# A change to a kernel

A Trainium2 kernel in raw Bass. Each change is traced through the code before it is run; then its result is given, and at the end why.

## The inputs

The reference program's inputs, by name, type and shape:

~~~text
x: float32 [8, 128, 256]
ctx_2048: float32 [8, 128, 256]
mask_BxS2_bf1: bool [8, 128]
L0_xattn_Wq: float32 [256, 256]
L0_xattn_bq: float32 [256]
L0_xattn_Wkv: float32 [256, 512]
L0_xattn_bkv: float32 [512]
L0_xattn_Wp: float32 [256, 256]
L0_xattn_bp: float32 [256]
L0_ffn_gate_w: float32 [8, 256]
L0_ffn_gate_proj_w: float32 [8, 176, 256]
L0_ffn_up_proj_w: float32 [8, 176, 256]
L0_ffn_down_proj_w: float32 [8, 256, 176]
L0_ffn_shared_gate_proj_w: float32 [704, 256]
L0_ffn_shared_up_proj_w: float32 [704, 256]
L0_ffn_shared_down_proj_w: float32 [256, 704]
L0_ffn_shared_expert_gate_w: float32 [1, 256]
L1_ffn_gate_weight: float32 [32, 256]
L1_ffn_gate_up_proj: float32 [32, 192, 256]
L1_ffn_down_proj: float32 [32, 256, 96]
L1_ffn_similarity: float32 [32, 32]
L2_xattn_ln_w: float32 [256]
L2_xattn_ln_b: float32 [256]
L2_xattn_wq: float32 [2048, 256]
L2_xattn_wq_scale: float32 []
L2_xattn_q_in_scale: float32 [256]
L2_xattn_wqx: float32 [2048, 256]
L2_xattn_wqx_scale: float32 []
L2_xattn_qx_in_scale: float32 [256]
L2_xattn_wk: float32 [1024, 256]
L2_xattn_wk_scale: float32 []
L2_xattn_k_in_scale: float32 [256]
L2_xattn_wv: float32 [1024, 256]
L2_xattn_wv_scale: float32 []
L2_xattn_v_in_scale: float32 [256]
L2_xattn_w_kv_x: float32 [2048, 256]
L2_xattn_qln_w: float32 [128]
L2_xattn_qln_b: float32 [128]
L2_xattn_kln_w: float32 [128]
L2_xattn_kln_b: float32 [128]
L2_xattn_qxln_w: float32 [128]
L2_xattn_qxln_b: float32 [128]
L2_xattn_kxln_w: float32 [128]
L2_xattn_kxln_b: float32 [128]
L2_xattn_wproj: float32 [256, 4096]
L2_xattn_proj_w_scale: float32 []
L2_xattn_proj_in_scale: float32 []
L2_xattn_proj_smooth: float32 [4096]
L2_ffn_Wg: float32 [8, 256, 256]
L2_ffn_Wu: float32 [8, 256, 256]
L2_ffn_Wd: float32 [8, 256, 256]
L2_ffn_Wr: float32 [256, 8]
L2_ffn_temperature: float32 [1]
L3_xattn_Wq: float32 [256, 256]
L3_xattn_Wk: float32 [256, 64]
L3_xattn_Wv: float32 [256, 64]
L3_xattn_Wo: float32 [256, 256]
L3_ffn_router_weight: float32 [64, 256]
L3_ffn_gate_up_proj: float32 [64, 256, 192]
L3_ffn_down_proj: float32 [64, 96, 256]
~~~

## The kernel

This version passes the check below. Parts that the changes do not touch are left out, as marked.

~~~python
from contextlib import ExitStack
import numpy as np
import concourse.bass as bass
from concourse import mybir
F32 = mybir.dt.float32
BF16 = mybir.dt.bfloat16
I16 = mybir.dt.int16
I32 = mybir.dt.int32
U8 = mybir.dt.uint8
U32 = mybir.dt.uint32
ALU = mybir.AluOpType
ACT = mybir.ActivationFunctionType
AX = mybir.AxisListType.X
P = 128
D = 256
KD = D // P
B = 8
T = B * P
LN_EPS = 1e-5
HALF = 512
class Program:
    def __init__(self, nc, ctx, dram, out):
        self.nc, self.ctx, self.dram, self.out = nc, ctx, dram, out
        self.sems = []
    def sem(self, name):
        self.sems.append(self.nc.alloc_semaphore(name=name))
        return self.sems[-1]
    def credit(self, eng, sem, n):
        cell = self.credits[:, self.n_credits:self.n_credits + 1]
        self.n_credits += 1
        if eng is self.nc.scalar:
            eng.activation(cell, self.ident[:, 0:1], ACT.Copy).then_inc(sem, n)
        else:
            eng.memset(cell, 0.0).then_inc(sem, n)
    def sb(self, name, shape, dt=F32):
        return self.ctx.enter_context(self.nc.sbuf_tensor(name, shape, dt))
# ... lines 37 to 43 left out
    pg.sems = []
    pg.nc.all_engine_barrier()
def setup(pg):
    nc = pg.nc
    pg.x = pg.sb("x_res", [P, B, D])
    pg.xn = pg.sb("x_norm", [P, B, D])
    pg.xnT = pg.sb("x_normT", [P, KD, T])
    pg.ident = pg.sb("ident", [P, P])
    pg.identb = pg.sb("identb", [P, P], BF16)
    pg.credits, pg.n_credits = pg.sb("credits", [P, 64]), 0
    pg.ctxt = pg.sb("ctx_tok", [P, B, D])
    pg.ctxT = pg.sb("ctxT", [P, KD, T])
    x_in, id0, id1, c_in, c_tr, c_ev = (pg.sem(n) for n in ("x_in", "id_zero", "id_set", "ctx_in", "ctx_turned", "ctx_kept"))
    with ExitStack() as st:
        ps = [st.enter_context(nc.psum_tensor(f"su_ps{i}", [P, HALF], F32)) for i in range(4)]
# ... lines 59 to 65 left out
        def _(pool):
# ... lines 67 to 69 left out
            for m in (pg.ident, pg.identb):
                nc.gpsimd.affine_select(out=m[:], in_=m[:], compare_op=ALU.not_equal, fill=1.0, base=0,
                                        pattern=[[-1, P]], channel_multiplier=1).then_inc(id1, 1)
# ... lines 73 to 88 left out
def norm(pg, name, src):
# ... lines 90 to 92 left out
        pg.l2_weights = pg.sb("l2_w", [P, KD, 8192]), pg.nc.alloc_semaphore(name="l2_w_in")
    stats_in, mean_in, var_in, sd_in, rs_in, xn_in, turned, kept = (
        pg.sem(f"{name}_{n}") for n in ("stats", "meanvar", "vareps", "sd", "rstd", "xn", "turned", "kept"))
    with ExitStack() as st:
        stats = st.enter_context(nc.sbuf_tensor(f"{name}_st", [P, B, 6], F32))
        mv = st.enter_context(nc.sbuf_tensor(f"{name}_mv", [P, B, 2], F32))
        rs = st.enter_context(nc.sbuf_tensor(f"{name}_rs", [P, 3, B], F32))
        ps = [st.enter_context(nc.psum_tensor(f"{name}_ps{i}", [P, HALF], F32)) for i in range(4)]
# ... lines 101 to 141 left out
def experts(pg, name, n_chunks, slots, body, weights, scratch, tiles, segments):
# ... lines 143 to 146 left out
    gu_done, silu_done, mul_done, h_done, slot_free, added = (
        pg.sem(f"{name}_{n}") for n in ("gu_done", "silu_done", "mul_done", "h_done", "slot_free", "added"))
    def loop(eng, start, count, step):
        def one(base, i=None):
            n = base if i is None else i * body + base
            turn = base // slots if i is None else i * (body // slots) + base // slots
# ... lines 153 to 162 left out
    with ExitStack() as st:
        def sb(n, shape, dt=F32):
            return st.enter_context(nc.sbuf_tensor(f"{name}_{n}", shape, dt))
# ... lines 166 to 174 left out
        def _(sp):
            def rows(at, n):
# ... lines 177 to 192 left out
        def _(pe):
            pe.wait_ge(h_done, 2)
            for b in range(4):
                last = nc.tensor.matmul(y[:, 2 * b:2 * b + 2, :], zero[:, 0:P], zero[:], start=True, stop=False,
                                        skip_group_check=True)
# ... lines 198 to 228 left out
        def _(dve):
            nc.vector.memset(zero[:], 0.0).then_inc(h_done, 2)
            tile = [0]
            def step(c, slot, turn):
                buf = tile[0]
                for half in range(2):
                    cols = slice(half * HALF, (half + 1) * HALF)
# ... lines 236 to 263 left out
        self.eng, self.sem, self.n, self.base = eng, sem, 0, 0
    def add(self, ins):
        self.n += 1
        ins.then_inc(self.sem, 1)
# ... lines 268 to 272 left out
def router(pg, name, E, rows, w_key, scratch, allocate, pool_prog, act_prog, vector_prog, pe_prog=None, sp_prog=None, slots=None):
# ... lines 274 to 277 left out
    r.name, r.E, r.pg = name, E, pg
# ... lines 279 to 281 left out
    with ExitStack() as st:
        def sb(m, shape, dt=F32):
            return st.enter_context(nc.sbuf_tensor(f"{name}_{m}", shape, dt))
        def psum(m, shape, dt=F32):
            return st.enter_context(nc.psum_tensor(f"{name}_{m}", shape, dt))
# ... lines 287 to 292 left out
        r.at = sb("at", [P, B, 8], U32)
# ... lines 294 to 327 left out
        def _(act):
            act_prog(r, act)
            for g in range(2):
                act.wait_ge(r.turned, g + 1)
                nc.scalar.activation(r.cwT[:, g * HALF:(g + 1) * HALF], r.tp[g][0:rows, :], ACT.Copy).then_inc(r.kept, 1)
# ... lines 333 to 335 left out
def soft_vector(r, dve, ch):
# ... lines 337 to 339 left out
    v.tensor_tensor(r.ex[:], r.lg[:, :, 0:E], r.small[:, 0, :].unsqueeze(2).to_broadcast(wide), ALU.subtract).then_inc(r.vec_done, 1)
# ... lines 341 to 364 left out
def exp_scalar(r, act):
    act.wait_ge(r.vec_done, 1)
    r.pg.nc.scalar.activation(r.ex[:], r.ex[:], ACT.Exp).then_inc(r.act_done, 2)
def router_l0(pg, scratch):
    nc, E = pg.nc, 8
    def allocate(r, sb, psum):
        r.one = sb("one", [P, 2, B, E])
    def act_prog(r, act):
# ... lines 373 to 375 left out
        nc.scalar.activation(r.ex[:], r.ex[:], ACT.Exp).then_inc(r.act_done, 1)
# ... lines 377 to 382 left out
def router_l1(pg, scratch):
    nc, E, K, S = pg.nc, 32, 8, 4
    THRESHOLD = 0.5
    def allocate(r, sb, psum):
        r.one = sb("one", [P, B, K, E])
# ... lines 388 to 396 left out
        r.rows = [psum(f"rows{i}", [P, HALF]) for i in range(2)]
    def pool_prog(r, pool):
# ... lines 399 to 401 left out
        nc.gpsimd.affine_select(out=r.sim[:], in_=r.sim[:], compare_op=ALU.not_equal, fill=1.0, base=0,
                                pattern=[[-1, P]], channel_multiplier=1).then_inc(r.const_steps, 1)
# ... lines 404 to 426 left out
    def vector_prog(r, dve, ch):
# ... lines 428 to 432 left out
        one = r.one[:].rearrange("p b k e -> p (b k) e")
        v.tensor_tensor(one, r.io[:].unsqueeze(1).to_broadcast([P, B * K, E]),
                        r.atf[:].rearrange("p b k -> p (b k)").unsqueeze(2).to_broadcast([P, B * K, E]), ALU.is_equal).then_inc(r.vec_done, 1)
# ... lines 436 to 439 left out
        for t in range(B):
            dve.wait_ge(r.pe_done, 3 + t // 4)
            rows = r.rows[t // 4][:, (t % 4) * P:(t % 4 + 1) * P].rearrange("p (j e) -> p j e", e=E)
# ... lines 443 to 449 left out
        top, keep, kept_w, moved_w, seen = flat
# ... lines 451 to 469 left out
        v.tensor_reduce(r.cw[:], r.one[:].rearrange("p b k e -> p b e k"), AX, ALU.add).then_inc(r.route, 1)
    router(pg, "l1r", E, E, "l1_router", scratch, allocate, pool_prog, act_prog, vector_prog, pe_prog, sp_prog)
def router_l2(pg, scratch):
    nc, E = pg.nc, 8
    CENTER, LOWER, UPPER = 1.0 / np.e, 0.5 - np.log(4.0 / 3.0), 0.5
    def allocate(r, sb, psum):
        r.one = sb("one", [P, 2, B, E])
# ... lines 477 to 481 left out
    def sp_prog(r, sp):
        sp.dma_start(r.temp[:, 0:1], pg.dram["l2_temp"].unsqueeze(0).to_broadcast([P, 1])).then_inc(r.const_in, 16)
    def act_prog(r, act):
        act.wait_ge(r.vec_done, 1)
        act.wait_ge(r.logits, 1)
        nc.scalar.activation(r.inh[:], r.lg[:, :, 0:E], ACT.Sigmoid, scale=r.temp[:, 1:2]).then_inc(r.act_done, 1)
        act.wait_ge(r.vec_done, 2)
        nc.scalar.activation(r.ex[:], r.dist[:, 1], ACT.Exp, scale=-1.0 / 0.1).then_inc(r.act_done, 1)
        nc.scalar.activation(r.fb[:], r.dist[:, 1], ACT.Exp, scale=-1.0 / 0.3).then_inc(r.act_done, 1)
    def vector_prog(r, dve, ch):
# ... lines 492 to 494 left out
        v.reciprocal(r.temp[:, 1:2], r.temp[:, 0:1]).then_inc(r.vec_done, 1)
        dve.wait_ge(r.act_done, 1)
        ch.add(v.tensor_scalar(r.zone[:, 0], r.inh[:], float(LOWER), None, ALU.is_ge))
# ... lines 498 to 505 left out
        ch.add(v.tensor_reduce(r.small[:, 0, :], r.ex[:], AX, ALU.add))
        ch.link(v.tensor_reduce(r.small[:, 1, :], r.fb[:], AX, ALU.add))
        ch.add(v.tensor_scalar(r.small[:, 0, :], r.small[:, 0, :], 1e-8, None, ALU.is_lt))
        ch.link(v.tensor_scalar(r.small[:, 1, :], r.small[:, 1, :], 1e-8, None, ALU.max))
        ch.link(v.reciprocal(r.small[:, 2, :], r.small[:, 1, :]))
        ch.link(v.tensor_tensor(r.fb[:], r.fb[:], r.small[:, 2, :].unsqueeze(2).to_broadcast(wide), ALU.mult))
        ch.link(v.tensor_tensor(r.fb[:], r.fb[:], r.ex[:], ALU.subtract))
        ch.link(v.tensor_tensor(r.fb[:], r.fb[:], r.small[:, 0, :].unsqueeze(2).to_broadcast(wide), ALU.mult))
        ch.link(v.tensor_tensor(r.ex[:], r.ex[:], r.fb[:], ALU.add))
        ch.link(v.tensor_reduce(r.small[:, 1, :], r.ex[:], AX, ALU.add))
        ch.link(v.tensor_scalar(r.small[:, 1, :], r.small[:, 1, :], 1e-8, None, ALU.max))
        ch.link(v.reciprocal(r.small[:, 2, :], r.small[:, 1, :]))
        v.tensor_tensor(r.cw[:], r.ex[:], r.small[:, 2, :].unsqueeze(2).to_broadcast(wide), ALU.mult).then_inc(r.route, 1)
    router(pg, "l2r", E, E, "l2_router", scratch, allocate, iota_pool, act_prog, vector_prog, None, sp_prog)
def router_l3(pg, scratch):
    nc, E, CAPACITY = pg.nc, 64, 128
    def allocate(r, sb, psum):
        r.left = sb("left", [P, B, E])
        r.mask = sb("mask", [P, B, E], BF16)
        r.before = sb("before", [P, P], BF16)
        r.ones = sb("ones", [P, P], BF16)
        r.pos = psum("pos", [P, B, E])
    def pool_prog(r, pool):
        nc.gpsimd.memset(r.ones[:], 1.0).then_inc(r.const_steps, 1)
        pool.wait_ge(r.const_steps, 1)
        nc.gpsimd.affine_select(out=r.before[:], in_=r.ones[:], compare_op=ALU.is_gt, fill=0.0, base=0,
                                pattern=[[1, P]], channel_multiplier=-1).then_inc(r.const_steps, 1)
    def pe_prog(r, pe):
        pe.wait_ge(r.const_steps, 2)
        pe.wait_ge(r.vec_done, 2)
        for t in range(B):
            for u in range(t + 1):
                last = nc.tensor.matmul(r.pos[:, t, :], (r.before if u == t else r.ones)[:], r.mask[:, u, :],
                                        start=(u == 0), stop=(u == t))
        last.then_inc(r.pe_done, 1)
    def vector_prog(r, dve, ch):
        v = nc.vector
        wide = [P, B, E]
        dve.wait_ge(r.logits, 1)
        soft_vector(r, dve, ch)
        for t in range(B):
            ch.add(v.max(r.best[:, t, :], r.ex[:, t, :]))
        ch.wait()
        for t in range(B):
            ch.add(v.match_replace(r.left[:, t, :], r.best[:, t, :], r.ex[:, t, :], -1.0))
        ch.wait()
        v.tensor_scalar(r.mask[:], r.left[:], 0.0, None, ALU.is_lt).then_inc(r.vec_done, 1)
        ch.link(v.tensor_reduce(r.small[:, 0, :], r.best[:], AX, ALU.add))
        ch.link(v.reciprocal(r.small[:, 2, :], r.small[:, 0, :]))
        ch.link(v.tensor_tensor(r.ex[:], r.ex[:], r.small[:, 2, :].unsqueeze(2).to_broadcast(wide), ALU.mult))
        ch.link(v.tensor_tensor(r.ex[:], r.ex[:], r.mask[:], ALU.mult))
        dve.wait_ge(r.pe_done, 1)
        v.scalar_tensor_tensor(out=r.cw[:], in0=r.pos[:], scalar=float(CAPACITY), in1=r.ex[:], op0=ALU.is_lt, op1=ALU.mult).then_inc(r.route, 1)
    router(pg, "l3r", E, E, "l3_router", scratch, allocate, pool_prog, exp_scalar, vector_prog, pe_prog)
def carried(eng, body):
    body(0, 0, False, True)
    with eng.Fori(0, (B - 2) // 2) as i:
        body(i * 2 + 1, 1, True, True)
        body(i * 2 + 2, 0, True, True)
    body(B - 1, 1, True, True)
    body(B, 0, True, False)
def is_last(b):
    return isinstance(b, int) and b == B - 1
def behind(step, k, b, u, old, new, count):
    if k >= 0 and new:
        step(b, u, k)
    if k < 0 and old:
# ... lines 573 to 710 stand in the diff
    names = ("w_in", "mask_in", "mask_step", "limits", "rel", "slopes", "proj", "proj_kept", "v_done", "v_kept", "scores", "biased", "steps", "maxed",
             "exped", "p_turned", "p_kept", "pv", "scaled", "o_turned", "o_kept", "out", "added", "recips")
    s = {m: pg.sem(f"l3x_{m}") for m in names}
    with ExitStack() as st:
        def sb(m, shape, dt=F32):
            return st.enter_context(nc.sbuf_tensor(f"l3x_{m}", shape, dt))
        def psum(m, shape, dt=F32):
            return st.enter_context(nc.psum_tensor(f"l3x_{m}", shape, dt))
        wq = sb("wq", [P, KD, G * P])
        wk = sb("wk", [P, KD, G * P])
        wv = sb("wv", [P, KD, G * C])
        wo = sb("wo", [P, KD, D])
        mask = sb("mask", [P, T], U8)
        lim = sb("lim", [P, T])
        rel = sb("rel", [P, P])
        slope = sb("slope", [P, G * J, P])
        v = sb("v", [P, B, G * C])
        qT = sb("qT", [P, 2, G, P])
        kT = sb("kT", [P, 2, G, J, P])
        sc = sb("sc", [P, 2, J, P])
        p = sb("p", [P, G, J, P])
        pT = sb("pT", [P, 2, J, P])
        mx = sb("mx", [P, 2, J])
        sm = sb("sm", [P, 2, G, J])
        rs = sb("rs", [P, 2, G, J])
        on = sb("on", [P, 2, D])
        oT = sb("oT", [P, 2, KD, P])
        pr = [psum(f"pr{i}", [P, G, P]) for i in range(2)]
        s_ps = [psum(f"s{i}", [P, J, P]) for i in range(2)]
        t_ps = [psum(f"t{i}", [P, J, P]) for i in range(2)]
        o_ps = psum("o", [P, 512])
        f_ps = psum("f", [P, 512])
        block = st.enter_context(nc.Block())
        @block.sync
        def _(sp):
            for m, t in (("l3_wq", wq), ("l3_wk", wk), ("l3_wv", wv), ("l3_wo", wo)):
                sp.dma_start(t[:], pg.dram[m]).then_inc(s["w_in"], 16)
            sp.dma_start(mask[:], pg.dram["mask"].rearrange("b t -> (b t)").unsqueeze(0).to_broadcast([P, T])).then_inc(s["mask_in"], 16)
        @block.gpsimd
        def _(pool):
            nc.gpsimd.iota(rel[:], [[1, P]], 0, -1, allow_small_or_imprecise_dtypes=True).then_inc(s["rel"], 1)
            nc.gpsimd.memset(kT[:], 0.0).then_inc(s["rel"], 1)
            pool.wait_ge(s["rel"], 2)
            base = np.float32(2.0 ** (-8.0 / (G * J)))
            for h in range(G * J):
                nc.gpsimd.tensor_scalar(slope[:, h, :], rel[:], float(base ** np.float32(h + 1)), None, ALU.mult).then_inc(s["slopes"], 1)
        @block.tensor
        def _(pe):
            pe.wait_ge(s["w_in"], 64)
            for t in range(B):
                for k in range(KD):
                    last = nc.tensor.matmul(s_ps[0][:].rearrange("p j n -> p (j n)")[:, t * 64:(t + 1) * 64],
                                            pg.ctxT[:, k, t * P:(t + 1) * P], wv[:, k, :], start=(k == 0), stop=(k == KD - 1))
            last.then_inc(s["v_done"], 1)
            def project(b):
                pe.wait_ge(s["proj_kept"], b * 2 + 2)
                for n, (w, src) in enumerate(((wq, pg.xnT), (wk, pg.ctxT))):
                    for g in range(G):
                        for k in range(KD):
                            last = nc.tensor.matmul(pr[n][:, g, :], w[:, k, g * P:(g + 1) * P], src[:, k, bass.ds(b * P, P)],
                                                    start=(k == 0), stop=(k == KD - 1))
                    last.then_inc(s["proj"], 1)
            def score(b, u, g):
                pe.wait_ge(s["biased"], b * G + g + 1)
                nc.tensor.matmul(s_ps[g % 2][:], qT[:, u, g, :], kT[:, u, g], start=True, stop=True).then_inc(s["scores"], 1)
            def turn(b, u, g):
                pe.wait_ge(s["exped"], b * G + g + 3)
                pe.wait_ge(s["p_kept"], b * G + g + 3)
                for j in range(J):
                    last = nc.tensor.transpose(t_ps[g % 2][:, j, :], p[:, g, j, :], pg.ident[:])
                last.then_inc(s["p_turned"], 1)
            def value(b, u, g):
                pe.wait_ge(s["p_kept"], b * G + g + 5)
                if g == 0:
                    pe.wait_ge(s["scaled"], b + 1)
                for j in range(J):
                    h = g * J + j
                    last = nc.tensor.matmul(o_ps[:, h * C:(h + 1) * C], pT[:, g % 2, j, :],
                                            v[:, bass.ds(b, 1), g * C:(g + 1) * C].rearrange("p o c -> p (o c)"), start=True, stop=True)
                last.then_inc(s["pv"], 1)
            def turn_output(b, u):
                pe.wait_ge(s["scaled"], b + 2)
                pe.wait_ge(s["added"], b + 1)
                for k in range(KD):
                    last = nc.tensor.transpose(f_ps[:, k * P:(k + 1) * P], on[:, u, k * P:(k + 1) * P], pg.ident[:])
                last.then_inc(s["o_turned"], 1)
            def output(b, u):
                pe.wait_ge(s["o_kept"], b + 1)
                for k in range(KD):
                    last = nc.tensor.matmul(f_ps[:, D:2 * D], oT[:, u, k, :], wo[:, k, :], start=(k == 0), stop=(k == KD - 1))
                last.then_inc(s["out"], 1)
            def body(b, u, old, new):
                if new:
                    pe.wait_ge(s["proj_kept"], b * 2 + 4)
                for g in range(G):
                    if new:
                        score(b, u, g)
                    behind(turn, g - 2, b, u, old, new, G)
                    if old and g == 3:
# ... lines 810 to 812 left out
                    behind(value, g - 3, b, u, old, new, G)
# ... lines 814 to 819 left out
        def _(act):
            act.wait_ge(s["rel"], 2)
            act.wait_ge(s["v_done"], 1)
            nc.scalar.activation(v[:].rearrange("p b c -> p (b c)"), s_ps[0][:].rearrange("p j n -> p (j n)"), ACT.Copy).then_inc(s["v_kept"], 1)
            act.wait_ge(s["v_kept"], 1)
            pg.credit(nc.scalar, s["proj_kept"], 2)
            def queries(b, u):
                act.wait_ge(s["proj"], b * 2 + 1)
                nc.scalar.activation(qT[:, u], pr[0][:], ACT.Copy, scale=0.25).then_inc(s["proj_kept"], 1)
            def keys(b, u):
                act.wait_ge(s["proj"], b * 2 + 2)
                for j in range(J):
                    rows = slice(32 * j, 32 * j + 32)
                    last = nc.scalar.activation(kT[rows, u, :, j, :], pr[1][rows], ACT.Copy)
                last.then_inc(s["proj_kept"], 1)
            def exps(b, u, g):
                act.wait_ge(s["maxed"], b * G + g + 1)
                act.wait_ge(s["p_kept"], b * G + g + 1)
                for j in range(J):
                    last = nc.scalar.activation(p[:, g, j, :], sc[:, g % 2, j, :], ACT.Exp, bias=mx[:, g % 2, j:j + 1],
                                                accum_out=sm[:, u, g, j:j + 1])
                last.then_inc(s["exped"], 1)
            def keep_output(b, u):
                act.wait_ge(s["o_turned"], b + 1)
                nc.scalar.activation(oT[:, u].rearrange("p k n -> p (k n)"), f_ps[:, 0:D], ACT.Copy).then_inc(s["o_kept"], 1)
            def body(b, u, old, new):
                for g in range(G):
                    if old and g == 3:
                        keep_output(b - 1, 1 - u)
                    if new:
                        exps(b, u, g)
                    if new and g == 1 and not is_last(b):
                        queries(b + 1, 1 - u)
                    if new and g == 2 and not is_last(b):
                        keys(b + 1, 1 - u)
# ... lines 855 to 858 left out
        def _(dve):
# ... lines 860 to 870 left out
            def scores(b, u, g):
                n = b * G + g
                dve.wait_ge(s["scores"], n + 1)
                dve.wait_ge(s["exped"], n + 1)
                nc.vector.tensor_tensor(sc[:, g % 2], s_ps[g % 2][:], slope[:, g * J:(g + 1) * J, :], ALU.add).then_inc(s["biased"], 1)
# ... lines 876 to 879 left out
                nc.vector.tensor_reduce(mx[:, g % 2, :], sc[:, g % 2], AX, ALU.max, negate=True).then_inc(s["maxed"], 1)
            def keep(b, u, g):
                dve.wait_ge(s["p_turned"], b * G + g + 1)
                nc.vector.tensor_copy(pT[:, g % 2], t_ps[g % 2][:]).then_inc(s["p_kept"], 1)
            def scale(b, u):
                dve.wait_ge(s["exped"], b * G + G + 2)
                nc.vector.reciprocal(rs[:, u], sm[:, u]).then_inc(s["recips"], 1)
                dve.wait_ge(s["recips"], b + 1)
                dve.wait_ge(s["pv"], b * G + G)
                nc.vector.tensor_tensor(on[:, u, :].rearrange("p (h c) -> p h c", c=C), o_ps[:, 0:D].rearrange("p (h c) -> p h c", c=C),
                                        rs[:, u].rearrange("p g j -> p (g j)").unsqueeze(2).to_broadcast([P, G * J, C]), ALU.mult).then_inc(s["scaled"], 1)
            def add(b, u):
                dve.wait_ge(s["out"], b + 1)
                xb = pg.x[:, bass.ds(b, 1), :].rearrange("p o d -> p (o d)")
                nc.vector.tensor_tensor(xb, xb, f_ps[:, D:2 * D], ALU.add).then_inc(s["added"], 1)
            def body(b, u, old, new):
                for g in range(G):
                    if old and g == 3:
                        scale(b - 1, 1 - u)
                    if new:
                        scores(b, u, g)
                    behind(keep, g - 2, b, u, old, new, G)
                    if old and g == 3:
                        add(b - 1, 1 - u)
# ... lines 904 to 910 left out
LNW, LNB, IN_SCALE, AFFINE, SMOOTH = 0, KD, 2 * KD, 2 * KD + 4 * KD, 2 * KD + 4 * KD + 8
N_COLS = SMOOTH + 32
Q_, QX, K_, V_ = range(4)
def attention_l2(pg):
    nc, G, DH = pg.nc, 8, 128
    U = 4
# ... lines 917 to 920 left out
    with outer:
        def ob(m, shape, dt=F32):
            return outer.enter_context(nc.sbuf_tensor(f"l2x_{m}", shape, dt))
# ... lines 924 to 926 left out
        cols = ob("cols", [P, N_COLS])
        scales = ob("scales", [P, 6])
        cols_in, lnt, inverse, divided, steps, rounded, scaled, wp_kept = (
            pg.sem(f"l2q_{m}") for m in ("cols_in", "ln_affine", "inverse", "divided", "steps", "rounded", "scaled", "wp_kept"))
        wp_in = [pg.sem(f"l2q_wp_in{i}") for i in range(2)]
        with ExitStack() as st:
            def sb(m, shape, dt=F32):
                return st.enter_context(nc.sbuf_tensor(f"l2q_{m}", shape, dt))
# ... lines 935 to 944 left out
            def _(sp):
                sp.dma_start(cols[:], pg.dram["l2_cols"]).then_inc(cols_in, 16)
                sp.dma_start(scales[:], pg.dram["l2_scales"].unsqueeze(0).to_broadcast([P, 6])).then_inc(cols_in, 16)
# ... lines 948 to 952 left out
            def _(act):
                act.wait_ge(cols_in, 32)
                for k in range(KD):
                    nc.scalar.activation(lnT[:, k, :], pg.xnT[:, k, :], ACT.Identity, scale=cols[:, LNW + k:LNW + k + 1],
                                         bias=cols[:, LNB + k:LNB + k + 1]).then_inc(lnt, 1)
                act.wait_ge(inverse, 1)
                act.wait_ge(lnt, KD)
                for n, (k, j) in enumerate(jobs):
# ... lines 961 to 963 left out
                    nc.scalar.activation(z[:, n % 2], lnT[:, k, :], ACT.Copy, scale=rin[:, c:c + 1]).then_inc(divided, 1)
            @block.gpsimd
            def _(pool):
                def keep(q):
                    pool.wait_ge(wp_in[q % 2], 16 * (q // 2) + 16)
                    nc.gpsimd.tensor_copy(wp[:, 2 * q:2 * q + 2, :], wps[:, q % 2]).then_inc(wp_kept, 1)
# ... lines 970 to 991 left out
        with ExitStack() as st:
            def sb(m, shape, dt=F32):
                return st.enter_context(nc.sbuf_tensor(f"l2x_{m}", shape, dt))
            def psum(m, shape, dt=F32):
                return st.enter_context(nc.psum_tensor(f"l2x_{m}", shape, dt))
# ... lines 997 to 1001 left out
            half = sb("half", [P, 5, U])
            mv = sb("mv", [P, 4, U, 2])
            bn = sb("bn", [P, 4, U, 6])
            rs = sb("rs", [P, 4, 3, U])
# ... lines 1006 to 1008 left out
            mx = sb("mx", [P, 2, U])
            sm = sb("sm", [P, 2, U])
            rsm = sb("rsm", [P, 2, U])
            p, pT = (pg.xn[:, 4 * i:4 * i + 4, :].rearrange("p (i a) (c n) -> p i (a c) n", a=2, c=2) for i in range(2))
# ... lines 1013 to 1017 left out
            pr = [psum(f"pr{i}", [P, U, DH]) for i in range(2)]
            tr = psum("tr", [P, U, P])
            s_ps = [psum(f"s{i}", [P, U, P]) for i in range(2)]
            pt = psum("pt", [P, U, P])
            o_ps = psum("o", [P, U, P])
# ... lines 1023 to 1141 left out
            def _(act):
# ... lines 1143 to 1149 left out
                def fn(pi, ai, zi):
                    for t in range(8):
                        if pi is not None and t < 8:
# ... lines 1153 to 1155 left out
                            scale = scales[:, which:which + 1] if which is not None else 1.0
                            dst = flat(raw[:, (2 * side + t) % 4]) if t < 6 else v[:, side, (t - 6) * W:(t - 5) * W]
                            nc.scalar.activation(dst, flat(pr[t % 2][:]), ACT.Copy, scale=scale).then_inc(s["raw"], 1)
                        if job := due(t, 1, ai, zi):
                            _, a, m = job
                            act.wait_ge(s["maxed"], m + 1)
                            for j in range(U):
                                last = nc.scalar.activation(p[:, a % 2, j, :], s_ps[a % 2][:, j, :], ACT.Exp, bias=mx[:, a % 2, j:j + 1],
                                                            accum_out=sm[:, a % 2, j:j + 1])
# ... lines 1165 to 1187 left out
            def _(dve):
# ... lines 1189 to 1199 left out
                def fn(pi, ai, zi):
# ... lines 1201 to 1210 left out
                            nc.vector.tensor_reduce(mx[:, a % 2, :], s_ps[a % 2][:], AX, ALU.max, negate=True).then_inc(s["maxed"], 1)
# ... lines 1212 to 1231 left out
                    if zi is not None and zi[1] == 1:
                        b = zi[0]
                        dve.wait_ge(s["y_done"], b + 1)
                        xb = pg.x[:, bass.ds(b, 1), :].rearrange("p o d -> p (o d)")
# ... lines 1236 to 1238 left out
def attention_l0(pg):
    nc, H, C = pg.nc, 16, 16
    R = 3 * C
    outer = ExitStack()
    with outer:
        def ob(m, shape, dt=F32):
            return outer.enter_context(nc.sbuf_tensor(f"l0x_{m}", shape, dt))
# ... lines 1246 to 1254 left out
        with ExitStack() as st:
            def sb(m, shape, dt=F32):
                return st.enter_context(nc.sbuf_tensor(f"l0p_{m}", shape, dt))
            wq = sb("wq", [P, KD, D])
            wkv = sb("wkv", [P, KD, 2 * D])
            bias = sb("bias", [P, 3, D])
# ... lines 1261 to 1268 left out
            ps = [st.enter_context(nc.psum_tensor(f"l0p_ps{i}", [P, 512], F32)) for i in range(8)]
# ... lines 1270 to 1329 left out
            def _(dve):
# ... lines 1331 to 1341 left out
                for n in range(2):
                    a = qk[:, n].rearrange("p b (h c) -> p (b h) c", c=C)
                    f = 0.25 if n == 0 else 1.0
                    top, scale, inv = small[:, 0], (sq[:].rearrange("p b h -> p (b h)") if n == 0 else small[:, 1]), small[:, 2]
# ... lines 1346 to 1375 left out
        with ExitStack() as st:
            def sb(m, shape, dt=F32):
                return st.enter_context(nc.sbuf_tensor(f"l0m_{m}", shape, dt))
            def psum(m, shape, dt=F32):
                return st.enter_context(nc.psum_tensor(f"l0m_{m}", shape, dt))
            qs = sb("qs", [R, 2, H, P], BF16)
            ss = sb("ss", [P, 2, 2, H])
            mx = sb("mx", [P, 2, 2])
            pf = sb("pf", [P, 4, T])
            pi = sb("pi", [P, 4, T], BF16)
            pT = sb("pT", [P, 2, T], BF16)
            sm = sb("sm", [P, 2, H])
            rs = sb("rs", [P, 2, H])
            on = sb("on", [P, 2, D])
            oT = sb("oT", [P, 2, KD, P])
            s_ps = [psum(f"s{i}", [P, T]) for i in range(2)]
            t_ps = [psum(f"t{i}", [P, T], BF16) for i in range(2)]
            o_ps = psum("o", [P, 512])
            f_ps = psum("f", [P, 512])
# ... lines 1395 to 1402 left out
                def body(b, u):
                    pool.wait_ge(s["added"], b + 1)
                    nc.gpsimd.tensor_copy(qs[:, u], qT[:, :, bass.ds(b * P, P)]).then_inc(s["staged"], 1)
                    for n, a in enumerate((sq, nsq)):
                        nc.gpsimd.tensor_copy(ss[:, u, n, :], a[:, bass.ds(b, 1), :].rearrange("p o h -> p (o h)")).then_inc(s["staged"], 1)
                tiles(nc.gpsimd, body)
            @block.tensor
            def _(pe):
                pe.wait_ge(s["wo_in"], 16)
                def score(b, u, h):
                    pe.wait_ge(s["exped"], b * H + h + 1)
                    for g in range(2):
                        last = nc.tensor.matmul(s_ps[h % 2][:, g * HALF:(g + 1) * HALF], qs[:, u, h, :], kT[:, h, g * HALF:(g + 1) * HALF],
                                                start=True, stop=True)
                    last.then_inc(s["scores"], 1)
                def turn(b, u, h):
                    pe.wait_ge(s["rounded"], b * H + h + 5)
                    pe.wait_ge(s["kept"], b * H + h + 3)
                    for k in range(B):
                        last = nc.tensor.transpose(t_ps[h % 2][:, k * P:(k + 1) * P], pi[:, h % 4, k * P:(k + 1) * P], pg.identb[:])
                    last.then_inc(s["turned"], 1)
                def value(b, u, h):
                    pe.wait_ge(s["kept"], b * H + h + 5)
                    if h == 0:
                        pe.wait_ge(s["scaled"], b + 1)
                    for k in range(B):
                        last = nc.tensor.matmul(o_ps[:, h * C:(h + 1) * C], pT[:, h % 2, k * P:(k + 1) * P], v[:, k, h * C:(h + 1) * C],
                                                start=(k == 0), stop=(k == B - 1))
                    last.then_inc(s["pv"], 1)
# ... lines 1432 to 1437 left out
                def output(b, u):
                    pe.wait_ge(s["o_kept"], b * 2 + 2)
                    for k in range(KD):
                        last = nc.tensor.matmul(f_ps[:, D:2 * D], oT[:, u, k, :], wo[:, k, :], start=(k == 0), stop=(k == KD - 1))
                    last.then_inc(s["out"], 1)
                def body(b, u, old, new):
                    if new:
                        pe.wait_ge(s["staged"], b * 3 + 3)
                    for h in range(H if new else OUT_STEP + 1):
                        if new:
                            score(b, u, h)
                        behind(turn, h - 3, b, u, old, new, H)
                        behind(value, h - 4, b, u, old, new, H)
                        if old and h == TURN_STEP:
                            turn_output(b - 1, 1 - u)
                        if old and h == OUT_STEP:
                            output(b - 1, 1 - u)
# ... lines 1455 to 1464 left out
                def keep(b, u, h):
                    act.wait_ge(s["turned"], b * H + h + 1)
                    nc.scalar.activation(pT[:, h % 2, :], t_ps[h % 2][:], ACT.Copy).then_inc(s["kept"], 1)
# ... lines 1468 to 1471 left out
                def body(b, u, old, new):
                    if new:
                        act.wait_ge(s["staged"], b * 3 + 3)
                    for h in range(H if new else OUT_STEP + 1):
                        if new:
                            exps(b, u, h)
                        behind(keep, h - 3, b, u, old, new, H)
                        if old and h == TURN_STEP:
                            keep_output(b - 1, 1 - u)
# ... lines 1481 to 1486 left out
                def top(b, u, h):
                    n = b * H + h
                    dve.wait_ge(s["scores"], n + 1)
                    dve.wait_ge(s["exped"], n + 1)
                    nc.vector.tensor_reduce(mx[:, h % 2, 0:1], s_ps[h % 2][:], AX, ALU.max).then_inc(s["maxed"], 1)
                    dve.wait_ge(s["maxed"], n + 1)
                    nc.vector.tensor_scalar(mx[:, h % 2, 1:2], mx[:, h % 2, 0:1], ss[:, u, 1, h:h + 1], float(np.log(255.0)), ALU.mult, ALU.add)\
                        .then_inc(s["biased"], 1)
# ... lines 1495 to 1499 left out
                def scale(b, u):
                    nc.vector.reciprocal(rs[:, u], sm[:, u]).then_inc(s["recip"], 1)
                    dve.wait_ge(s["recip"], b + 1)
                    dve.wait_ge(s["pv"], b * H + H)
                    nc.vector.tensor_tensor(on[:, u, :].rearrange("p (h c) -> p h c", c=C), o_ps[:, 0:D].rearrange("p (h c) -> p h c", c=C),
                                            rs[:, u].unsqueeze(2).to_broadcast([P, H, C]), ALU.mult).then_inc(s["scaled"], 1)
                def add(b, u):
                    dve.wait_ge(s["out"], b + 1)
                    xb = pg.x[:, bass.ds(b, 1), :].rearrange("p o d -> p (o d)")
                    nc.vector.tensor_tensor(xb, xb, f_ps[:, D:2 * D], ALU.add).then_inc(s["added"], 1)
                def body(b, u, old, new):
                    if new:
                        dve.wait_ge(s["staged"], b * 3 + 3)
                    for h in range(H if new else OUT_STEP + 2):
                        if new:
                            top(b, u, h)
                        behind(rounding, h - 2, b, u, old, new, H)
                        if old and h == 3:
                            scale(b - 1, 1 - u)
                        if old and h == OUT_STEP + 1:
                            add(b - 1, 1 - u)
# ... lines 1521 to 1532 left out
        pg = Program(nc, ctx, dram, out)
# ... lines 1534 to 1562 left out
def ffn_chunks(gate, up, down, group, per):
    E, F, _ = gate.shape
# ... lines 1565 to 1591 left out
    cols = [v["L2_xattn_ln_w"].reshape(2, 128), v["L2_xattn_ln_b"].reshape(2, 128)]
# ... lines 1593 to 1623 left out
~~~

## The check

Each version is built for the chip and then run in the instruction-level simulator with its race detector on. The run must end, and the outputs must be finite and agree with the reference within bounds. A version can fail by a data race, a semaphore race, a deadlock, NaN or inf, wrong values, a read of memory that it has not written, or a refusal by the build. The simulator fills memory that was never written with NaN and refuses most reads of bytes that still belong to an earlier tile.

## Change 1, to the kernel above

~~~diff
--- before.py
+++ after.py
@@ -573,138 +573,187 @@
         step(b - 1, 1 - u, k + count)
 def attention_l1(pg):
     nc, H, C = pg.nc, 8, 16
-    sems = ("const", "staged", "scores", "maxed", "exped", "recip", "p_turned", "p_kept", "pv", "scaled", "o_turned", "added")
-    const, staged, scores, maxed, exped, recip, p_turned, p_kept, pv, scaled, o_turned, added = (pg.sem(f"l1x_{m}") for m in sems)
+    Q = 2 * B
+    sems = ("const", "masks", "qm_in", "cb_in", "vz_in", "scores", "maxed", "nm_turned", "augmented", "shifted", "exped", "pv",
+            "recip", "scaled", "added")
+    const, masks, qm_in, cb_in, vz_in, scores, maxed, nm_turned, augmented, shifted, exped, pv, recip, scaled, added = (
+        pg.sem(f"l1x_{m}") for m in sems)
     with ExitStack() as st:
         def sb(m, shape, dt=F32):
             return st.enter_context(nc.sbuf_tensor(f"l1x_{m}", shape, dt))
         def psum(m, shape, dt=F32):
             return st.enter_context(nc.psum_tensor(f"l1x_{m}", shape, dt))
         quarter = sb("quarter", [P, 2])
-        qm = sb("qm", [P, 2, 2, D])
-        cb = sb("cb", [P, 2, D])
-        p = sb("p", [P, 4, 2, D])
-        pT = sb("pT", [P, 4, 2, D])
-        mx = sb("mx", [P, 2, 2])
-        sm = sb("sm", [P, 2, 2, H])
-        rs = sb("rs", [P, 2, 2, H])
-        on = sb("on", [P, 2, 2, P])
-        s_ps = [psum(f"s{i}", [P, 2, D]) for i in range(2)]
-        t_ps = [psum(f"t{i}", [P, 2, D]) for i in range(2)]
-        o_ps = [psum(f"o{i}", [P, 2, D]) for i in range(2)]
-        f_ps = [psum(f"f{i}", [P, 2 * D]) for i in range(2)]
+        own = sb("own", [P, 2])
+        other = sb("other", [P, 2])
+        qm = sb("qm", [P, 2, B, D])
+        cb = sb("cb", [P, 2, B, D])
+        vz = sb("vz", [P, 2, KD, T])
+        ones = sb("ones", [P, 2, 32])
+        nm = sb("nm", [P, 2, KD, P])
+        qa = sb("qa", [P, 2, D])
+        pT = sb("pT", [P, 2, 4, KD, D])
+        rec = sb("rec", [P, D])
+        on = sb("on", [P, 2, D])
+        ring = [psum(f"r{i}", [P, 2, 2 * D]) for i in range(3)]
+        nmT = psum("nmT", [P, 2 * D])
+        po = psum("po", [P, 2, D])
         block = st.enter_context(nc.Block())
+        split = (slice(0, 1), slice(1, B))
+        uses = []
+        slot_of = {}
+        for i in range(Q + 1):
+            for kind, q in (("s", i), ("t", i - 1)):
+                if 0 <= q < Q:
+                    for pr in range(2):
+                        slot_of[kind, q, pr] = len(uses)
+                        uses.append((kind, q, pr))
+        def freed(eng, kind, q, pr):
+            u = slot_of[kind, q, pr]
+            if u >= 3:
+                k, q0, p0 = uses[u - 3]
+                eng.wait_ge(maxed if k == "s" else exped, 2 * q0 + p0 + 1)
+            return ring[u % 3]
         @block.gpsimd
         def _(pool):
-            nc.gpsimd.memset(quarter[:], 1.0 / 4.0).then_inc(const, 1)
+            g = nc.gpsimd
+            g.memset(quarter[:], 1.0 / 4.0).then_inc(const, 1)
             pool.wait_ge(const, 1)
             for par in range(2):
                 for j in range(4):
                     rows = slice(32 * j, 32 * j + 32)
-                    nc.gpsimd.affine_select(out=quarter[rows, par:par + 1], in_=quarter[rows, par:par + 1],
-                                            compare_op=(ALU.is_gt if par == 0 else ALU.is_ge), fill=0.0,
-                                            base=(C if par == 0 else -C), pattern=[[0, 1]],
-                                            channel_multiplier=(-1 if par == 0 else 1)).then_inc(const, 1)
+                    g.affine_select(out=quarter[rows, par:par + 1], in_=quarter[rows, par:par + 1],
+                                    compare_op=(ALU.is_gt if par == 0 else ALU.is_ge), fill=0.0,
+                                    base=(C if par == 0 else -C), pattern=[[0, 1]],
+                                    channel_multiplier=(-1 if par == 0 else 1)).then_inc(const, 1)
             pool.wait_ge(const, 9)
-            def body(b, u):
-                pool.wait_ge(added, b + 1)
-                nc.gpsimd.tensor_copy(cb[:, u, :], pg.ctxt[:, bass.ds(b, 1), :].rearrange("p o d -> p (o d)")).then_inc(staged, 1)
-                for par in range(2):
-                    nc.gpsimd.tensor_tensor(qm[:, u, par, :], pg.xn[:, bass.ds(b, 1), :].rearrange("p o d -> p (o d)"),
-                                            quarter[:, par:par + 1].to_broadcast([P, D]), ALU.mult).then_inc(staged, 1)
-            with nc.gpsimd.Fori(0, B // 2) as i:
-                for u in range(2):
-                    body(i * 2 + u, u)
+            g.memset(nm[:], 0.0).then_inc(const, 1)
+            g.memset(vz[:], 0.0).then_inc(vz_in, 1)
+            g.memset(ones[:], 0.0).then_inc(vz_in, 1)
+            pool.wait_ge(vz_in, 2)
+            for par in range(2):
+                cols = slice(C * par, C * par + C)
+                g.memset(ones[:, par, cols], 1.0).then_inc(vz_in, 1)
+                for k in range(KD):
+                    g.tensor_copy(vz[:, par, k, :].rearrange("p (n c) -> p n c", c=32)[:, :, cols],
+                                  pg.ctxT[:, k, :].rearrange("p (n c) -> p n c", c=32)[:, :, cols]).then_inc(vz_in, 1)
+            for b in range(B):
+                pool.wait_ge(scaled, b + 1)
+                g.tensor_tensor(pg.x[:, b, :], pg.x[:, b, :], on[:, b % 2, :], ALU.add).then_inc(added, 1)
         @block.tensor
         def _(pe):
-            def score(b, u, h):
-                n = b * H + h
-                pe.wait_ge(exped, n + 1)
-                rows = slice(32 * (h // 2), 32 * (h // 2) + 32)
-                for m in range(2):
-                    last = nc.tensor.matmul(s_ps[h % 2][:, m, :], qm[rows, u, h % 2, m * P:(m + 1) * P], cb[rows, u, :],
-                                            start=True, stop=True)
+            def score(q, pr):
+                b, par = divmod(q, 2)
+                ps = freed(pe, "s", q, pr)
+                if pr == 0 and q < 4:
+                    pe.wait_ge(qm_in, min(q, 2) + 1 if q < 2 else 4)
+                    pe.wait_ge(cb_in, min(q, 2) + 1 if q < 2 else 4)
+                for mh in range(2):
+                    for jj in range(2):
+                        rows = slice(32 * (2 * pr + jj), 32 * (2 * pr + jj) + 32)
+                        last = nc.tensor.matmul(ps[:, jj, mh * D:(mh + 1) * D], qm[rows, par, b, mh * P:(mh + 1) * P], cb[rows, par, b, :],
+                                                start=True, stop=True)
                 last.then_inc(scores, 1)
-            def turn(b, u, h):
-                n = b * H + h
-                pe.wait_ge(exped, n + 3)
-                pe.wait_ge(p_kept, n + 3)
-                for m in range(2):
-                    for k in range(2):
-                        last = nc.tensor.transpose(t_ps[h % 2][:, k, m * P:(m + 1) * P], p[:, h % 4, m, k * P:(k + 1) * P], pg.ident[:])
-                last.then_inc(p_turned, 1)
-            def value(b, u, h):
-                n = b * H + h
-                pe.wait_ge(p_kept, n + 5)
-                for m in range(2):
-                    for k in range(2):
-                        last = nc.tensor.matmul(o_ps[u][:, m, h * C:(h + 1) * C], pT[:, h % 4, k, m * P:(m + 1) * P],
-                                                pg.ctxT[:, k, bass.ds(b * P + h * C, C)], start=(k == 0), stop=(k == 1))
+            def turn_max(q):
+                pe.wait_ge(maxed, 2 * q + 2)
+                if q >= 1:
+                    pe.wait_ge(augmented, q)
+                for mh in range(2):
+                    last = nc.tensor.transpose(nmT[:, mh * P:(mh + 1) * P], nm[:, q % 2, mh, :], pg.ident[:])
+                last.then_inc(nm_turned, 1)
+            def shift(q, pr):
+                b, par = divmod(q, 2)
+                ps = freed(pe, "t", q, pr)
+                if pr == 0:
+                    pe.wait_ge(augmented, q + 1)
+                for nh in range(2):
+                    for jj in range(2):
+                        rows = slice(32 * (2 * pr + jj), 32 * (2 * pr + jj) + 32)
+                        last = nc.tensor.matmul(ps[:, jj, nh * D:(nh + 1) * D], cb[rows, par, b, nh * P:(nh + 1) * P], qa[rows, par, :],
+                                                start=True, stop=True)
+                last.then_inc(shifted, 1)
+            def value(q):
+                b, par = divmod(q, 2)
+                pe.wait_ge(exped, 2 * q + 2)
+                if par == 0 and b >= 1:
+                    pe.wait_ge(scaled, b)
+                if q == 0:
+                    pe.wait_ge(vz_in, 2 + 2 + 2 * KD)
+                for nh in range(KD):
+                    for what in range(2):
+                        for j in range(4):
+                            rows = slice(32 * j, 32 * j + 32)
+                            w = vz[:, par, nh, b * P + 32 * j:b * P + 32 * j + 32] if what == 0 else ones[:, par, :]
+                            last = nc.tensor.matmul(po[rows, what, :], w, pT[:, par, j, nh, :], start=(par == 0 and nh == 0 and what == 0),
+                                                    stop=(par == 1 and nh == 1), skip_group_check=True)
                 last.then_inc(pv, 1)
-            def output(b, u):
-                pe.wait_ge(scaled, b + 1)
-                pe.wait_ge(added, b + 1)
-                for m in range(2):
-                    last = nc.tensor.transpose(f_ps[u][:, m * P:(m + 1) * P], on[:, u, m, :], pg.ident[:])
-                last.then_inc(o_turned, 1)
-            def body(b, u, old, new):
-                if new:
-                    pe.wait_ge(staged, b * 3 + 3)
-                for h in range(H):
-                    if new:
-                        score(b, u, h)
-                    behind(turn, h - 2, b, u, old, new, H)
-                    behind(value, h - 3, b, u, old, new, H)
-                    if old and h == 4:
-                        output(b - 1, 1 - u)
-            carried(nc.tensor, body)
+            for i in range(Q + 2):
+                if i < Q:
+                    score(i, 0)
+                if 0 <= i - 1 < Q:
+                    turn_max(i - 1)
+                if i < Q:
+                    score(i, 1)
+                if 0 <= i - 2 < Q:
+                    value(i - 2)
+                if 0 <= i - 1 < Q:
+                    shift(i - 1, 0)
+                    shift(i - 1, 1)
         @block.scalar
         def _(act):
-            pg.credit(nc.scalar, exped, 2)
-            def body(b, u, old, new):
-                for h in range(H if new else 0):
-                    n = b * H + h
-                    act.wait_ge(maxed, n + 1)
-                    act.wait_ge(p_kept, n + 1)
-                    for m in range(2):
-                        last = nc.scalar.activation(p[:, h % 4, m, :], s_ps[h % 2][:, m, :], ACT.Exp, bias=mx[:, h % 2, m:m + 1],
-                                                    accum_out=sm[:, u, m, h:h + 1])
-                    last.then_inc(exped, 1)
-            carried(nc.scalar, body)
+            act.wait_ge(masks, 2)
+            for half in split:
+                for par in range(2):
+                    nc.scalar.activation(cb[:, par, half, :], pg.ctxt[:, half, :], ACT.Identity, scale=own[:, par:par + 1],
+                                         bias=other[:, par:par + 1]).then_inc(cb_in, 1)
+            for q in range(Q):
+                for pr in range(2):
+                    act.wait_ge(shifted, 2 * q + pr + 1)
+                    if q >= 2:
+                        act.wait_ge(pv, q - 1)
+                    ps = ring[slot_of["t", q, pr] % 3]
+                    nc.scalar.activation(pT[:, q % 2, 2 * pr:2 * pr + 2].rearrange("p j k n -> p (j k n)"),
+                                         ps[:].rearrange("p j n -> p (j n)"), ACT.Exp).then_inc(exped, 1)
         @block.vector
         def _(dve):
-            pg.credit(nc.vector, added, 2)
-            pg.credit(nc.vector, p_kept, 4)
-            def top(b, u, h):
-                n = b * H + h
-                dve.wait_ge(scores, n + 1)
-                dve.wait_ge(exped, n + 1)
-                nc.vector.tensor_reduce(mx[:, h % 2, :], s_ps[h % 2][:], AX, ALU.max, negate=True).then_inc(maxed, 1)
-            def keep(b, u, h):
-                dve.wait_ge(p_turned, b * H + h + 1)
-                nc.vector.tensor_copy(pT[:, h % 4], t_ps[h % 2][:]).then_inc(p_kept, 1)
-            def scale(b, u):
-                dve.wait_ge(exped, b * H + H + 2)
-                nc.vector.reciprocal(rs[:, u], sm[:, u]).then_inc(recip, 1)
+            v = nc.vector
+            dve.wait_ge(const, 10)
+            v.tensor_scalar(own[:], quarter[:], 4.0, None, ALU.mult).then_inc(masks, 1)
+            v.tensor_scalar(other[:], quarter[:], -4.0, 1.0, ALU.mult, ALU.add).then_inc(masks, 1)
+            for half in split:
+                for par in range(2):
+                    v.tensor_scalar(qm[:, par, half, :], pg.xn[:, half, :], quarter[:, par:par + 1], None, ALU.mult).then_inc(qm_in, 1)
+            def top(q, pr):
+                par = q % 2
+                z = C * (1 - par)
+                ps = ring[slot_of["s", q, pr] % 3]
+                out = nm[:, par].rearrange("p m (j r) -> p j m r", r=32)[:, 2 * pr:2 * pr + 2, :, z]
+                dve.wait_ge(scores, 2 * q + pr + 1)
+                v.tensor_reduce(out, ps[:].rearrange("p j (m n) -> p j m n", m=2), AX, ALU.max, negate=True).then_inc(maxed, 1)
+            def augment(q):
+                b, par = divmod(q, 2)
+                dve.wait_ge(nm_turned, q + 1)
+                if q >= 2:
+                    dve.wait_ge(shifted, 2 * (q - 1))
+                if q == 0:
+                    dve.wait_ge(qm_in, 4)
+                v.tensor_tensor(qa[:, par, :], nmT[:, 0:D], qm[:, par, b, :], ALU.add).then_inc(augmented, 1)
+            def scale(b):
+                dve.wait_ge(pv, 2 * b + 2)
+                v.reciprocal(rec[:], po[:, 1, :]).then_inc(recip, 1)
                 dve.wait_ge(recip, b + 1)
-                dve.wait_ge(pv, b * H + H)
-                nc.vector.tensor_tensor(on[:, u].rearrange("p m (h c) -> p m h c", c=C),
-                                        o_ps[u][:, :, 0:P].rearrange("p m (h c) -> p m h c", c=C),
-                                        rs[:, u].unsqueeze(3).to_broadcast([P, 2, H, C]), ALU.mult).then_inc(scaled, 1)
-            def add(b, u):
-                dve.wait_ge(o_turned, b + 1)
-                xb = pg.x[:, bass.ds(b, 1), :].rearrange("p o d -> p (o d)")
-                nc.vector.tensor_tensor(xb, xb, f_ps[u][:, 0:D], ALU.add).then_inc(added, 1)
-            def body(b, u, old, new):
-                for h in range(H):
-                    if new:
-                        top(b, u, h)
-                    behind(keep, h - 2, b, u, old, new, H)
-                    if old and h == 3:
-                        scale(b - 1, 1 - u)
-                    if old and h == 5:
-                        add(b - 1, 1 - u)
-            carried(nc.vector, body)
+                if b >= 2:
+                    dve.wait_ge(added, b - 1)
+                v.tensor_tensor(on[:, b % 2, :], po[:, 0, :], rec[:], ALU.mult).then_inc(scaled, 1)
+            for i in range(Q + 3):
+                if i < Q:
+                    top(i, 0)
+                if i >= 4 and i % 2 == 0:
+                    scale((i - 4) // 2)
+                if 0 <= i - 1 < Q:
+                    augment(i - 1)
+                if i < Q:
+                    top(i, 1)
 def attention_l3(pg):
     nc, G, J, C = pg.nc, 4, 4, 16
     FMAX = float(np.finfo(np.float32).max)
~~~

### Trace

1. Hunks in order.
 - Semaphores: 12 names become 15.
 - SBUF: `qm` and `cb` are held for all tiles and both parities. `own`, `other`, `vz`, `ones`, `nm`, `qa` and `rec` are new; `p`, `mx`, `sm` and `rs` go.
 - PSUM: three `ring` tiles, `nmT` and `po`.
 - `uses`, `slot_of` and `freed` give the ring order.
 - Pool: masks, zero fills, `vz` copies, and the add into `pg.x`.
 - PE: `score`, `turn_max`, `shift`, `value`.
 - ACT: `cb`, then `Exp` into `pT`.
 - DVE: masks, `qm`, `top`, `augment`, `scale`.
 - The credits and `carried` calls go, with the waits on `staged`, `p_turned`, `p_kept` and `o_turned`.

2. Space. A ring tile is 2*512*4 = 4 KiB, two banks, so three take 6. `nmT` is 2 KiB and `po` 2*256*4 = 2 KiB. That is 8 banks, all of PSUM; the old block also took 8. In SBUF `qm`, `cb`, `vz` and `pT` are 16 KiB each and the rest about 8 KiB, near 72 KiB. The printed residents are about 41 KiB, plus 64 KiB if `l2_w` is live: about 177 KiB of the 208 usable. It fits on the printed lines.

3. Arithmetic. For `par` 0, `quarter` is 0.25 on the first 16 rows of each 32, so `own` is 1 there and `other` is 1 on the remaining 16. `cb` therefore holds ones on the other parity's rows. Do these ones spoil `score`? `qm` is zero on those rows, so no. `nm` is zero except at column 32j+z, with z = 16 for `par` 0 and 0 for `par` 1, a row of the other parity. After the transpose, `qa = nmT + qm` has minus the maximum at that row, which meets a one in `cb`. `shift` thus yields s[m,n] - max[m], with n on partitions.

4. Shapes. `top` reads [P,2,2,256] and writes [P,2,2]: j steps 32 elements and m steps 128. The `Exp` operands are both 1024 elements, and (j, nh, m) order agrees on both sides. `augment` and `scale` each take one PSUM tensor input, and Pool touches SBUF only. `vz` copies are [P,32,16]. All are legal.

5. First writers.
 - `const` counts 1+8+1 = 10, and DVE waits for 10 before it reads `quarter` or writes `nm`.
 - ACT waits `masks` 2.
 - `vz_in` counts 2 + 2*(1+2) = 8, equal to `2 + 2 + 2 * KD`; Pool itself waits for 2 between the fills and the partial writes.
 - `qm_in` and `cb_in` run half 0 par 0, half 0 par 1, then half 1. The waits are 1 for q=0, 2 for q=1, 4 for q=2 and 3. Tile b≥1 starts at q=2, so these match.
 - `augment` waits `qm_in` 4 for DVE's own writes.

6. Ring order. `uses` is s0p0, s0p1 | s1p0, s1p1, t0p0, t0p1 | s2p0, s2p1, t1p0, t1p1 | and so on. PE issues in that order, with `turn_max` and `value` between. u=3 waits `maxed` 1; u=4 `maxed` 2; u=7 (s2p1) waits for t0p0, `exped` 1; u=8 `exped` 2; u=9 (t1p1) waits for s2p0, `maxed` 5. At the end t15p0 waits for s15p1 and t15p1 for t14p0. Every reuse is guarded by the reader of that very slot.

7. Can the waits close a cycle? Take i=8.
 - `score(8,0)` needs `maxed` 16, from `top(7,1)` of DVE's previous turn.
 - `turn_max(7)` needs `maxed` 16 and `augmented` 7, from `augment(6)` in DVE turn 7.
 - `score(8,1)` needs `exped` 13, from shift(6,0), issued by PE in turn 7.
 - `value(6)` needs `exped` 14 and `scaled` 3. `scale(2)` runs in DVE turn 8 after `top(8,0)` and needs `pv` 6, from `value(5)` in PE turn 7.
 - `shift(7,0)` needs `augmented` 8, which needs `nm_turned` 8, already issued, and `shifted` 12, from turn 7.
 - `shift(7,1)` needs `maxed` 17, from `top(8,0)`.

 None points forward. `exps(q)` needs `pv` q-1, from `value(q-2)` in PE turn q, before `shift(q)` in turn q+1.

8. Ends. At PE turn 17 `value(15)` raises `pv` to 16; DVE turn 18 runs `scale(7)`, waiting for 16. Pool's last wait is `scaled` 8. At i=0 and 1 nothing waits for credits, since reuse waits begin only when an earlier use exists. No wait is left over.

9. Reuse of small buffers.
 - `nm[par]`: DVE has waited `nm_turned` q+1 in `augment(q)` before `top(q+2,0)`.
 - `nmT`: `turn_max(q)` waits `augmented` q.
 - `qa[par]`: `augment(q)` waits `shifted` 2q-2, both shifts of q-2.
 - `pT[par]`: `pv` q-1 covers `value(q-2)`.
 - `on[b%2]`: `added` b-1 covers the add of b-2.
 - `rec`: `scale(b)` waits `pv` 2b+2, and `value(2b)` had waited `scaled` b, so the former reader is done; `recip` orders the reread.
 - Every counter has one producing engine.

10. Bank conflicts on PE. The PSUM page of the Trainium skill warns that different row tiles must not write one bank at once. In each call of `score` or `shift`, `jj` picks both the row group and the bank, so within one use each bank of a slot sees one row group; the slot's next use has the other `pr`, hence another row group, and is ordered by the reuse waits of step 6. `value` contracts 128 rows and writes four column tiles of `po`'s bank on disjoint partitions, which that page allows. DVE reads `po` after `pv` 2b+2, and the next write waits `scaled` b+1.

11. Accumulation in `po`. `start` is set only for `par == 0 and nh == 0 and what == 0`. Does the `what=1` group, never started, add to stale sums from the former tile? The PSUM page says the first flag clears the bits of the whole 2 KiB bank on the written quadrants. The `what=0` matmul for row block j clears quadrant j, columns 256-511 included. The first `what=1` matmul of that quadrant follows, finds clear bits and overwrites. Later ones add. No other start falls in that bank until the next tile, so `par` 1 adds to `par` 0. `skip_group_check=True` is given, as in the printed experts code.

12. Result rows. `vz` and `ones` have zero columns for the other parity, so adding both parities leaves the right head in each row. Each denominator is a positive sum with its largest term near 1, so `rec` is finite. `po` is [token, m], as is `pg.x[:, b, :]`, so dropping the old output transpose is right.

13. Column tiles with K=128 and M=32 start at partitions 0, 32, 64 and 96; the tensor engine page of the Trainium skill lists those starts as valid. The printed row slices already use 96 on the operand side.

14. Weighing. No fault was found. The riskiest access is the unstarted `what=1` half of `po`, closed by `start=(par == 0 and nh == 0 and what == 0)` clearing the whole bank per quadrant. The ring reuse is closed by `eng.wait_ge(maxed if k == "s" else exped, 2 * q0 + p0 + 1)`. The forecast is a pass; residual doubt lies in left-out allocations and in how the builder takes column tiles.

Verdict before the run: it passes the check (chance of passing: 80 in 100).

### Result

The version passed the check. It also gave the right result on a Trainium2 chip.

## Why change 1 passed

A near version failed with a data race:

~~~text
RaceCondition: Serialization hazard (Pool instruction with Q7 core 0 writing SBUF partitions 32-47 then Pool instruction with Q7 core 2 writing SBUF partitions 32-47): the earlier instruction is Pool instruction #44 and engine Pool is only synchronized with Pool instructions through #38 when the current instruction issues; two Q7 cores both reading, or both writing, the same 16 SBUF partitions at the same time can corrupt data and hang the Pool engine (seen on trn2 hardware). Make the Pool engine wait for the earlier instruction's completion before it issues the current one.
Earlier instruction:
[cut]
~~~

From that version to this one:

~~~diff
--- before.py
+++ after.py
@@ -627,4 +627,5 @@
                                     base=(C if par == 0 else -C), pattern=[[0, 1]],
                                     channel_multiplier=(-1 if par == 0 else 1)).then_inc(const, 1)
+            pool.wait_ge(const, 9)
             g.memset(nm[:], 0.0).then_inc(const, 1)
             g.memset(vz[:], 0.0).then_inc(vz_in, 1)
~~~

The easiest place to break is on Pool, between the eight `affine_select` instructions on `quarter[rows, par:par + 1]` and `g.memset(nm[:], 0.0)`. Each select starts at partition 32j, and Q7 cores count from the start partition, so for j = 1 core 0 writes partitions 32-47. The `nm` memset starts at partition 0, so core 2 writes 32-47.

The rule, from the message, is that two cores must not both write the same 16 partitions at once. The buffers need not overlap: here they are `quarter` and `nm`. The GPSIMD page adds that consecutive Pool instructions are no barrier between cores.

`pool.wait_ge(const, 9)` keeps it right: 1 memset plus 8 selects make 9. Without that line, the near version's message names core 0, then core 2, both writing 32-47, with Pool synchronized only through #38 while the earlier instruction is #44. If #38 is the `quarter` memset awaited by `pool.wait_ge(const, 1)`, #44 is the sixth select, `par` 1 and j = 1, which does start at 32. The message as printed is cut, so the pair is likely, not named.

The passing version also has the earlier wait for 1, which separates the `quarter` memset from the selects. The later Pool writes start at partition 0.

The trace in hindsight. No step reached the place where the near version fails. Step 5 counts `const` as 1+8+1 = 10 for DVE and names Pool's wait for 2, but not `pool.wait_ge(const, 9)` or the cores' shares. The pass was forecast on other grounds, mainly ring reuse in step 6 and accumulation in step 11.

Step 7 is false in one detail: "`shifted` 12, from turn 7". The twelfth increment is `shift(5, 1)`, which PE issues in turn 6; the conclusion that nothing points forward stands.

The result settles the doubts of step 14 on left-out allocations and column tiles: the build accepted them and the chip gave the right result.

To carry over. When a Pool instruction is placed after Pool instructions that start at other partitions, work out which Q7 core writes each 16 partitions and check for a completion wait between them, even if the buffers differ.
